# Edge-row pass: the duplicate-weight column is folded into the edge tiles and the scatter-add matmul, and table zeroing is spread over the main loop

A Trainium2 kernel in raw Bass, reviewed for correctness before it was run.

## The reference

~~~python
import numpy as np
import jax
import jax.numpy as jnp
def _softmax(x, axis=-1):
    return jax.nn.softmax(x, axis=axis)
def _gelu(x):
    return jax.nn.gelu(x, approximate=True)
def _silu(x):
    return jax.nn.silu(x)
def _sigmoid(x):
    return jax.nn.sigmoid(x)
def _layernorm(x, axis=-1, eps=1e-05):
    m = jnp.mean(x, axis=axis, keepdims=True)
    v = jnp.var(x, axis=axis, keepdims=True)
    return (x - m) / jnp.sqrt(v + eps)
def _scatter_add(tgt, idx, src, axis=0):
    return tgt.at[idx].add(src)
def _segment_sum(src, seg, n):
    return jax.ops.segment_sum(src, seg, n)
kernel_name = 'mk_gnn_resnorm_d2_gnn_r8_65776c'
def setup_inputs(seed: int=0):
    np.random.seed(seed)
    _w = jnp.asarray
    def _rec_inputs():
        import jax
        import jax.numpy as jnp
        _gk = jax.random.key(seed)
        x = -0.0003713 + 1 * jax.random.normal(jax.random.fold_in(_gk, 1), (6250, 128), jnp.float32)
        src = jax.random.randint(jax.random.fold_in(_gk, 2), (100000,), 0, 6250, jnp.int32)
        dst = jnp.minimum((6250 * jax.random.uniform(jax.random.fold_in(_gk, 3), (100000,)) ** 2.0).astype(jnp.int32), 49999)
        _o = jnp.argsort(dst, stable=True)
        src = src[_o]
        dst = dst[_o]
        edge_attr_128 = 2.93046e-05 + 1.00006 * jax.random.normal(jax.random.fold_in(_gk, 11), (100000, 128), jnp.float32)
        edge_attr_16 = 0.000268479 + 0.999861 * jax.random.normal(jax.random.fold_in(_gk, 12), (100000, 16), jnp.float32)
        edge_weight = jax.random.uniform(jax.random.fold_in(_gk, 14), (100000,), jnp.float32, 0.0, 9.99999)
        return (x, src, dst, edge_attr_128, edge_attr_16, edge_weight)
    x, src, dst, edge_attr_128, edge_attr_16, edge_weight = _rec_inputs()
    def _L0_gnn_setup():
        import jax, jax.numpy as jnp
        import numpy as np
        N_NODES = 12500
        N_EDGES = 80000
        HIDDEN = 128
        FILTERS = 128
        RADIAL = 50
        CUTOFF = 10.0
        def _linear_params(key, d_in, d_out):
            kw, kb = jax.random.split(key)
            bound = 1.0 / np.sqrt(d_in)
            W = jax.random.uniform(kw, (d_in, d_out), jnp.float32, -bound, bound)
            b = jax.random.uniform(kb, (d_out,), jnp.float32, -bound, bound)
            return (W, b)
        def _gaussian_smearing(d):
            offsets = jnp.linspace(0.0, CUTOFF, RADIAL, dtype=d.dtype)
            coeff = -0.5 / (offsets[1] - offsets[0]) ** 2
            diff = d[:, None] - offsets[None, :]
            return jnp.exp(coeff * diff * diff)
        key = jax.random.key(seed)
        ks = jax.random.split(key, 12)
        x = jax.random.normal(ks[0], (N_NODES, HIDDEN), jnp.float32)
        edge_index = jax.random.randint(ks[1], (2, N_EDGES), 0, N_NODES, jnp.int64 if jax.config.jax_enable_x64 else jnp.int32)
        edge_attr = jax.random.normal(ks[2], (N_EDGES, 16), jnp.float32)
        distances = jax.random.uniform(ks[3], (N_EDGES,), jnp.float32, 0.0, CUTOFF)
        Wm1, bm1 = _linear_params(ks[4], 2 * HIDDEN + RADIAL, FILTERS)
        Wm2, bm2 = _linear_params(ks[5], FILTERS, FILTERS)
        Wm3, bm3 = _linear_params(ks[6], FILTERS, HIDDEN)
        Wu1, bu1 = _linear_params(ks[7], 2 * HIDDEN, HIDDEN)
        Wu2, bu2 = _linear_params(ks[8], HIDDEN, HIDDEN)
        Wi1, bi1 = _linear_params(ks[9], HIDDEN, HIDDEN)
        Wi2, bi2 = _linear_params(ks[10], HIDDEN, HIDDEN)
        return {'x': x, 'edge_index': edge_index, 'edge_attr': edge_attr, 'distances': distances, 'Wm1': Wm1, 'bm1': bm1, 'Wm2': Wm2, 'bm2': bm2, 'Wm3': Wm3, 'bm3': bm3, 'Wu1': Wu1, 'bu1': bu1, 'Wu2': Wu2, 'bu2': bu2, 'Wi1': Wi1, 'bi1': bi1, 'Wi2': Wi2, 'bi2': bi2}
    _L0_gnn_all = _L0_gnn_setup()
    _L0_gnn_in = {k: v for k, v in _L0_gnn_all.items() if k in ('Wm1', 'bm1', 'Wm2', 'bm2', 'Wm3', 'bm3', 'Wu1', 'bu1', 'Wu2', 'bu2', 'Wi1', 'bi1', 'Wi2', 'bi2')}
    del _L0_gnn_all
    def _L1_gnn_setup():
        import jax, jax.numpy as jnp
        import numpy as np
        C = 1.0
        MIN_NORM = 1e-15
        BALL_EPS = 0.004
        def _norm(v):
            return jnp.maximum(jnp.linalg.norm(v, axis=-1, keepdims=True), MIN_NORM)
        def artanh(y):
            return jnp.arctanh(jnp.clip(y, -1.0 + 1e-07, 1.0 - 1e-07))
        def logmap0(p, c):
            sqrt_c = c ** 0.5
            pn = _norm(p)
            return p / (sqrt_c * pn) * artanh(sqrt_c * pn)
        def expmap0(u, c):
            sqrt_c = c ** 0.5
            un = _norm(u)
            return jnp.tanh(sqrt_c * un) * u / (sqrt_c * un)
        def proj(x, c):
            xn = _norm(x)
            maxnorm = (1.0 - BALL_EPS) / c ** 0.5
            return jnp.where(xn > maxnorm, x / xn * maxnorm, x)
        key = jax.random.key(seed)
        k1, k2, k3, k4 = jax.random.split(key, 4)
        N, E, F = (12500, 80000, 128)
        x = 0.01 * jax.random.normal(k1, (N, F), dtype=jnp.float32)
        adj = jax.random.randint(k2, (2, E), 0, N, dtype=jnp.int64)
        edge_attr = jax.random.normal(k3, (E, F), dtype=jnp.float32)
        att_w = jax.random.normal(k4, (1, 3 * F), dtype=jnp.float32) * (1.0 / np.sqrt(3 * F))
        att_b = jnp.zeros((1,), dtype=jnp.float32)
        return {'x': x, 'adj': adj, 'edge_attr': edge_attr, 'att_w': att_w, 'att_b': att_b}
    _L1_gnn_all = _L1_gnn_setup()
    _L1_gnn_in = {k: v for k, v in _L1_gnn_all.items() if k in ('att_w', 'att_b')}
    del _L1_gnn_all
    return {'x': x, 'src': src, 'dst': dst, 'edge_attr_128': edge_attr_128, 'edge_attr_16': edge_attr_16, 'edge_weight': edge_weight, 'L0_gnn_Wm1': _L0_gnn_in['Wm1'], 'L0_gnn_bm1': _L0_gnn_in['bm1'], 'L0_gnn_Wm2': _L0_gnn_in['Wm2'], 'L0_gnn_bm2': _L0_gnn_in['bm2'], 'L0_gnn_Wm3': _L0_gnn_in['Wm3'], 'L0_gnn_bm3': _L0_gnn_in['bm3'], 'L0_gnn_Wu1': _L0_gnn_in['Wu1'], 'L0_gnn_bu1': _L0_gnn_in['bu1'], 'L0_gnn_Wu2': _L0_gnn_in['Wu2'], 'L0_gnn_bu2': _L0_gnn_in['bu2'], 'L0_gnn_Wi1': _L0_gnn_in['Wi1'], 'L0_gnn_bi1': _L0_gnn_in['bi1'], 'L0_gnn_Wi2': _L0_gnn_in['Wi2'], 'L0_gnn_bi2': _L0_gnn_in['bi2'], 'L1_gnn_att_w': _L1_gnn_in['att_w'], 'L1_gnn_att_b': _L1_gnn_in['att_b']}
def reference(x, src, dst, edge_attr_128, edge_attr_16, edge_weight, L0_gnn_Wm1, L0_gnn_bm1, L0_gnn_Wm2, L0_gnn_bm2, L0_gnn_Wm3, L0_gnn_bm3, L0_gnn_Wu1, L0_gnn_bu1, L0_gnn_Wu2, L0_gnn_bu2, L0_gnn_Wi1, L0_gnn_bi1, L0_gnn_Wi2, L0_gnn_bi2, L1_gnn_att_w, L1_gnn_att_b):
    import jax
    import jax.numpy as jnp
    def _L0_gnn_ref(x, edge_index, edge_attr, distances, Wm1, bm1, Wm2, bm2, Wm3, bm3, Wu1, bu1, Wu2, bu2, Wi1, bi1, Wi2, bi2):
        import jax, jax.numpy as jnp
        import numpy as np
        N_NODES = 12500
        N_EDGES = 80000
        HIDDEN = 128
        FILTERS = 128
        RADIAL = 50
        CUTOFF = 10.0
        def _linear_params(key, d_in, d_out):
            kw, kb = jax.random.split(key)
            bound = 1.0 / np.sqrt(d_in)
            W = jax.random.uniform(kw, (d_in, d_out), jnp.float32, -bound, bound)
            b = jax.random.uniform(kb, (d_out,), jnp.float32, -bound, bound)
            return (W, b)
        def _gaussian_smearing(d):
            offsets = jnp.linspace(0.0, CUTOFF, RADIAL, dtype=d.dtype)
            coeff = -0.5 / (offsets[1] - offsets[0]) ** 2
            diff = d[:, None] - offsets[None, :]
            return jnp.exp(coeff * diff * diff)
        silu = jax.nn.silu
        radial = _gaussian_smearing(distances)
        row, col = (edge_index[0], edge_index[1])
        edge_features = jnp.concatenate([x[row], x[col], radial], axis=-1)
        h = silu(edge_features @ Wm1 + bm1)
        h = silu(h @ Wm2 + bm2)
        messages = h @ Wm3 + bm3
        out = jax.ops.segment_sum(messages, col, num_segments=x.shape[0])
        u = silu(jnp.concatenate([x, out], axis=-1) @ Wu1 + bu1)
        u = u @ Wu2 + bu2
        u = silu(u @ Wi1 + bi1)
        return u @ Wi2 + bi2
    def _L1_gnn_ref(x, adj, edge_attr, att_w, att_b):
        import jax, jax.numpy as jnp
        import numpy as np
        C = 1.0
        MIN_NORM = 1e-15
        BALL_EPS = 0.004
        def _norm(v):
            return jnp.maximum(jnp.linalg.norm(v, axis=-1, keepdims=True), MIN_NORM)
        def artanh(y):
            return jnp.arctanh(jnp.clip(y, -1.0 + 1e-07, 1.0 - 1e-07))
        def logmap0(p, c):
            sqrt_c = c ** 0.5
            pn = _norm(p)
            return p / (sqrt_c * pn) * artanh(sqrt_c * pn)
        def expmap0(u, c):
            sqrt_c = c ** 0.5
            un = _norm(u)
            return jnp.tanh(sqrt_c * un) * u / (sqrt_c * un)
        def proj(x, c):
            xn = _norm(x)
            maxnorm = (1.0 - BALL_EPS) / c ** 0.5
            return jnp.where(xn > maxnorm, x / xn * maxnorm, x)
        N = x.shape[0]
        src, dst = (adj[0], adj[1])
        xt = logmap0(x, C)
        xs = xt[src]
        feats = jnp.concatenate([xs, xt[dst], edge_attr], axis=-1)
        adj_att = jax.nn.sigmoid(feats @ att_w.T + att_b)
        ones = jnp.ones((src.shape[0], 1), dtype=xt.dtype)
        agg_add = jax.ops.segment_sum(xs * adj_att, src, num_segments=N)
        cnt_src = jnp.maximum(jax.ops.segment_sum(ones, src, num_segments=N), 1.0)
        cnt_dst = jnp.maximum(jax.ops.segment_sum(ones, dst, num_segments=N), 1.0)
        mean_src = jax.ops.segment_sum(edge_attr, src, num_segments=N) / cnt_src
        mean_dst = jax.ops.segment_sum(edge_attr, dst, num_segments=N) / cnt_dst
        support_t = xt + agg_add + mean_src + mean_dst
        return proj(expmap0(support_t, C), C)
    edge_index = jnp.stack([src, dst])
    x = _layernorm(x + _L0_gnn_ref(x, edge_index, edge_attr_16, edge_weight, L0_gnn_Wm1, L0_gnn_bm1, L0_gnn_Wm2, L0_gnn_bm2, L0_gnn_Wm3, L0_gnn_bm3, L0_gnn_Wu1, L0_gnn_bu1, L0_gnn_Wu2, L0_gnn_bu2, L0_gnn_Wi1, L0_gnn_bi1, L0_gnn_Wi2, L0_gnn_bi2), axis=-1)
    x = _layernorm(x + _L1_gnn_ref(x, edge_index, edge_attr_128, L1_gnn_att_w, L1_gnn_att_b), axis=-1)
    return x
_drawn_inputs = setup_inputs
def setup_inputs(seed=0):
    import zlib
    import numpy as np
    out = dict(_drawn_inputs(seed))
    spreads = {}
    factors = {'edge_attr_128': 8.0,
     'edge_weight': 64.0,
     'L0_gnn_Wm1': 2.855,
     'L0_gnn_bm1': 25.737,
     'L0_gnn_bm2': 5.577,
     'L0_gnn_bu1': 26.791,
     'L0_gnn_bu2': 7.192,
     'L0_gnn_bi1': 4.473,
     'L1_gnn_att_w': 64.0}
    for name, (base, spread) in spreads.items():
        noise = np.random.default_rng([zlib.crc32(name.encode()), seed]).standard_normal(out[name].shape)
        drawn = base * np.exp(spread * noise) if base else spread * noise
        out[name] = jnp.asarray(drawn.astype(out[name].dtype))
    for name, factor in factors.items():
        out[name] = (out[name] * factor).astype(out[name].dtype)
    return out
~~~

## The kernel before

This version passed the check below.

Parts that the change does not touch are left out, as marked.

~~~python
N, E, H = 6250, 100000, 128
P = 128
NB = 49
NP = NB * P
ME = 512
M = 196
LASTB = E - ME
MASKED = (M * ME - E) // 4
TR = 6400
K = 4
RAD = 50
GRP = 4
W = 128
TOP = NP - W
NE, NGP, NOD, NST = 5, 3, 6, 5
FORCE = None
def edge0(m):
    return min(m * ME, LASTB)
class Plan:
    SEMS = {}
    def __init__(self, nc, ctx, prefix):
        self.nc, self.ctx, self.prefix = nc, ctx, prefix
        self.queues = {k: [] for k in ("pe", "act", "dve", "pool", "sp")}
        self.counts, self.owner = {}, {}
    def op(self, eng, fn, *waits, inc=None, n=1):
        if inc is not None:
            if inc not in self.counts:
                self.SEMS[self.prefix + inc] = self.ctx.enter_context(self.nc.semaphore(self.prefix + inc))
                self.counts[inc], self.owner[inc] = 0, eng
            assert self.owner[inc] == eng, inc
            self.counts[inc] += n
        self.queues[eng].append((fn, [w for w in waits if w is not None], inc, n))
        return self.at(inc) if inc is not None else None
    def at(self, inc):
# ... lines 35 to 44 left out
def gnn_kernel(nc, A, out):
# ... lines 46 to 49 left out
    ALU, ACT, AX = mybir.AluOpType, mybir.ActivationFunctionType, mybir.AxisListType
    V, S, T, G, SP = nc.vector, nc.scalar, nc.tensor, nc.gpsimd, nc.sync
    COEFF = -0.5 / (10.0 / 49.0) ** 2
    ctx = ExitStack()
    with ctx:
        pc = Plan(nc, ctx, "c_")
        op = pc.op
        def sb(name, shape, dt=f32):
            return ctx.enter_context(nc.sbuf_tensor(name, shape, dt))
        def dr(name, shape, dt=f32):
            return nc.dram_tensor(name, shape, dt, kind="Internal").ap()
# ... lines 61 to 78 left out
        banks = [ctx.enter_context(nc.psum_tensor(f"bank{i}", [P, 512], f32)) for i in range(8)]
# ... lines 80 to 134 left out
        assert ra.off <= 2 * NP
        stg = [ring.take([2, 2, 3 * H], bf16) for _ in range(NST)]
        stf = [ring.take([2, 256]) for _ in range(NST)]
        ring.off = 0
        def load(dst, src, eng="sp", name="ld"):
            e = {"sp": SP, "act": S}[eng]
            return op(eng, lambda: e.dma_start(dst, src), inc=f"{name}_{eng}", n=16)
        z0 = op("dve", lambda: V.memset(zerof, 0.0), inc="z0")
        zr = op("dve", lambda: V.memset(rows[64:128, :, 1, :], 0), inc="zr")
        for t, v in ((wc[0][:, :], 0.0), (wc[1][:, :], 0.0), (bias3[:, :, :], 0.0), (bm2r[:, :, :], 0.0), (zerob[:, :], 0.0),
                     (onesb[:, :], 1.0), (ones1, 1.0), (bt[:, :, :], 0.0)):
            z1 = op("dve", lambda t=t, v=v: V.memset(t, v), inc="z0")
        for j, nm in enumerate(("bm1", "bm2", "bu1", "bi2")):
            load(brow[0:1, j, :], A["L0_gnn_" + nm].rearrange("(o f) -> o f", o=1), name="brow")
        load(cst[:, :], A["consts"], "act", "cst")
        for u, name in enumerate(("src", "dst")):
            a = A[name]
            for r, (e0, n, p0, j) in enumerate(((0, P, 0, 0), (P * ME, 67, 0, 1), (LASTB, 1, 67, 1))):
                op("sp", lambda a=a, u=u, e0=e0, n=n, p0=p0, j=j: SP.dma_start(
                    rows[p0:p0 + n, u, j, :], a[e0:e0 + n * ME].rearrange("(m e) -> m e", e=ME)), zr, inc="ri" + name, n=16)
        full = NB - 1
        zx = op("dve", lambda: V.memset(x_sb[96:128, full, :], 0.0), inc="z0")
        for b0 in range(0, full, 12):
            op("act", lambda b0=b0: S.dma_start(x_sb[:, b0:b0 + 12, :],
                                                A["x"][b0 * P:(b0 + 12) * P, :].rearrange("(b p) f -> p b f", p=P)),
               inc="lx", n=16)
        op("act", lambda: S.dma_start(x_sb[0:N - full * P, full, :], A["x"][full * P:N, :]), zx, inc="lx", n=16)
        load(wm1a[:, :, :], A["L0_gnn_Wm1"][0:256, :].rearrange("(a p) f -> p a f", p=P))
        load(wm3, A["L0_gnn_Wm3"])
        load(wu1[:, :, :], A["L0_gnn_Wu1"].rearrange("(a p) f -> p a f", p=P))
        load(wu2, A["L0_gnn_Wu2"])
        load(wi1, A["L0_gnn_Wi1"])
        for j, nm in enumerate(("bm3", "bu2", "bi1")):
            load(bcol[:, j:j + 1], A["L0_gnn_" + nm].rearrange("(p o) -> p o", o=1))
        load(wm2[:, :], A["L0_gnn_Wm2"])
        load(wi2[:, :], A["L0_gnn_Wi2"])
        load(attw[:, :, :].rearrange("p a f -> p (a f)"), A["L1_gnn_att_w"].to_broadcast([P, 3 * H]))
        load(attb[:, :], A["L1_gnn_att_b"].rearrange("(o f) -> o f", o=1).to_broadcast([P, 1]))
        for i in range(2):
            op("sp", lambda i=i: SP.dma_start(wc[i][64 * i:64 * i + RAD, :], A["L0_gnn_Wm1"][256:256 + RAD, :]), z1,
               inc="ld_sp", n=16)
        wld, cld = pc.at("ld_sp"), pc.at("cst_act")
        def zero_tables(pl, k):
            for i in range(K):
                for j in range(5):
                    v = tabs[k][i].rearrange("(p r) c -> p (r c)", p=P)[:, j * 1280:(j + 1) * 1280]
                    z = pl.op("sp", lambda v=v: SP.dma_start(
                        v.rearrange("p (a f) -> p a f", f=H),
                        zerof.rearrange("p (o f) -> p o f", o=1).to_broadcast([P, 10, H])), z0, inc="tz", n=16)
            return z
        op("dve", lambda: V.tensor_copy(identb[:, :], ident), cld, inc="c0")
        c0 = op("dve", lambda: V.tensor_copy(iotab[:, :], iota), inc="c0")
        cur, t = brow.rearrange("o a f -> o (a f)"), None
        for k in range(3):
            c1 = op("dve", lambda k=k, cur=cur: V.tensor_copy(bpart[0:1, k, :], cur), t, pc.at("brow_sp"), inc="c1")
            if k < 2:
                nxt = bres[0:1, k, :]
                t = op("dve", lambda k=k, cur=cur, nxt=nxt: V.tensor_tensor(nxt, cur, bpart[0:1, k, :], ALU.subtract), c1,
                       inc="c1")
                cur = nxt
        for k in range(3):
            b3 = op("sp", lambda k=k: SP.dma_start(bias3[k:k + 1, :, :].rearrange("o a f -> o (a f)"), bpart[0:1, k, :]),
                    c1, z1, inc="b3", n=16)
        tcp = {}
        nt = 0
        for u, (k, name) in enumerate((("s", "src"), ("d", "dst"))):
            ri = pc.at("ri" + name)
            r = rows[:, u]
            op("dve", lambda r=r: V.tensor_single_scalar(rlo, r, 127, ALU.bitwise_and), ri, tcp.get("cv"), inc="r0")
            d0 = op("dve", lambda r=r: V.tensor_single_scalar(rhi, r, 7, ALU.logical_shift_right), inc="r0")
            op("dve", lambda: V.tensor_copy(rlf, rlo), d0, tcp.get("pe"), inc="r0")
# ... lines 206 to 217 left out
        cols0 = pc.at("r1")
        w = op("dve", lambda: V.scalar_tensor_tensor(out=mds[:, :, :], in0=hi["s"][:, :, :], scalar=128.0,
                                                     in1=lo["s"][:, :, :], op0=ALU.mult, op1=ALU.add), cols0, inc="r2")
        w2 = op("dve", lambda: V.scalar_tensor_tensor(out=rel[:, :, :], in0=hi["d"][:, :, :], scalar=128.0,
                                                      in1=lo["d"][:, :, :], op0=ALU.mult, op1=ALU.add), inc="r2")
        w = op("dve", lambda: V.tensor_copy(gis[:, :, :], mds[:, :, :]), w, inc="r2")
        w = op("dve", lambda: V.tensor_scalar(mds[:, :, :], mds[:, :, :], dummy, None, ALU.subtract), w, inc="r2")
        op("dve", lambda: V.memset(mds[0:MASKED, :, M - 1], 0.0), w, inc="r2")
        for t in (lo["s"], hi["s"], lo["d"], hi["d"]):
            cols = op("dve", lambda t=t: V.memset(t[0:MASKED, :, M - 1], -1.0), w2, inc="r2")
        op("dve", lambda: V.tensor_reduce(mn, rows[:, 1], AX.X, ALU.min), pc.at("ridst"), inc="r3")
        d = op("dve", lambda: V.tensor_reduce(mx, rows[:, 1], AX.X, ALU.max), inc="r3")
        d = op("dve", lambda: V.tensor_scalar(bs, mn, float(TOP), None, ALU.min), d, inc="r3")
        op("dve", lambda: V.tensor_copy(bsr, bs.rearrange("p (a o) -> p a o", o=1).to_broadcast([P, 2, P])), d, inc="r3")
        d = op("dve", lambda: V.tensor_tensor(mx, mx, bs, ALU.subtract), d, inc="r3")
# ... lines 233 to 307 left out
        op("pe", lambda: T.matmul(banks[7][:, 0:NB], zerob[:, 0:P], zerob[:, 0:NB], start=True, stop=False,
                                  skip_group_check=True), wready, inc="acc0")
        def tail_norm(pl, state):
            def dv(fn, *w):
                state["dv"] = pl.op("dve", fn, state.get("dv"), *w, inc="nd")
# ... lines 313 to 320 left out
        def log_scale(dv, ac):
# ... lines 322 to 332 left out
            for c in (1 / 5, 1 / 3, 1.0):
                dv(lambda: V.tensor_tensor(nb[6][:, :], nb[6][:, :], nb[5][:, :], ALU.mult))
                dv(lambda c=c: V.tensor_scalar(nb[6][:, :], nb[6][:, :], c, None, ALU.add))
            dv(lambda: V.tensor_scalar(nb[5][:, :], nb[4][:, :], 0.0625, None, ALU.is_lt))
            dv(lambda: V.tensor_tensor(nb[6][:, :], nb[6][:, :], nb[3][:, :], ALU.subtract))
            dv(lambda: V.tensor_tensor(nb[6][:, :], nb[6][:, :], nb[5][:, :], ALU.mult))
            dv(lambda: V.tensor_tensor(nb[3][:, :], nb[3][:, :], nb[6][:, :], ALU.add))
            for j in range(2):
                dv(lambda j=j: V.tensor_tensor(ab[j][:, :], ab[j][:, :], nb[3][:, :], ALU.mult))
                for k in range(3):
                    dv(lambda j=j, k=k: V.tensor_copy(abp[:, j, k, :], ab[j][:, :]))
                    if k < 2:
                        dv(lambda j=j, k=k: V.tensor_tensor(ab[j][:, :], ab[j][:, :], abp[:, j, k, :], ALU.subtract))
        def image_scale(dv, ac):
            d = dv(lambda: V.tensor_scalar(nb[1][:, :], nb[1][:, :], 1e-30, None, ALU.max))
            a = ac(lambda: S.activation(nb[2][:, :], nb[1][:, :], ACT.Sqrt), d)
            a = ac(lambda: S.activation(nb[4][:, :], nb[2][:, :], ACT.Tanh), a)
            dv(lambda: V.reciprocal(nb[5][:, :], nb[2][:, :]), a)
            dv(lambda: V.tensor_tensor(nb[5][:, :], nb[5][:, :], nb[4][:, :], ALU.mult))
            dv(lambda: V.tensor_scalar(nb[4][:, :], nb[4][:, :], 1e-15, None, ALU.max))
            dv(lambda: V.reciprocal(nb[4][:, :], nb[4][:, :]))
            dv(lambda: V.tensor_scalar(nb[4][:, :], nb[4][:, :], 0.996, 1.0, ALU.mult, ALU.min))
            dv(lambda: V.tensor_tensor(nb[5][:, :], nb[5][:, :], nb[4][:, :], ALU.mult))
        def radial_load(pl, g, wb, free):
            h = GRP // 2
            for half in range(2):
                for c in range(h):
                    e0 = edge0(g * GRP + half * h + c)
                    t = pl.op("sp", lambda half=half, c=c, e0=e0: SP.dma_start(
                        wb[64 * half:64 * half + 64, c, :],
                        A["edge_weight"][e0:e0 + ME].rearrange("(o e) -> o e", o=1).to_broadcast([64, ME])), free,
                        inc=f"wb{g % 2}", n=16)
            return t
        def radial_square(pl, wb, loaded):
            return pl.op("act", lambda: S.activation(wb, wb, ACT.Square, bias=noff), loaded, inc="rsq")
        def radial(pl, wb, rd, a, free):
            return pl.op("act", lambda: S.activation(rd.rearrange("p c (s e) -> p c e s", s=4),
                                                     wb.rearrange("p c (e s) -> p c e s", s=4), ACT.Exp, scale=COEFF), a, free,
                         inc="rex")
        pf = Plan(nc, ctx, "f_")
        fo = pf.op
        rx.off = rt.off = ra.off = ring.off = 0
        gp = [rx.take([4, 3 * H], bf16) for _ in range(NGP)]
        rad = [rx.take([2, ME]) for _ in range(2)]
        wbc = [rx.take([2, ME]) for _ in range(2)]
        qw = [ring.take([3 * H], bf16) for _ in range(3)]
        ea = [ring.take([4, H]) for _ in range(NE)]
        prod = ring.take([4, H])
        ohd = [ring.take([4, W]) for _ in range(NOD)]
        ohl = [ring.take([4, P], bf16) for _ in range(4)]
        ohh = [ring.take([4, P], bf16) for _ in range(4)]
        ohtd = [ring.take([4, P], bf16) for _ in range(3)]
        ohts = [ring.take([8, P], bf16) for _ in range(2)]
        ohlf = [ring.take([4, P]) for _ in range(2)]
        sel = [ring.take([4, P]) for _ in range(2)]
        idf = ring.take([4])
        idx = [ring.take([4], i32) for _ in range(3)]
        mk = ring.take([4, 52])
        oha = [ring.take([4, NB]) for _ in range(2)]
        lg, at = [ring.take([4]) for _ in range(2)], [ring.take([4]) for _ in range(2)]
        bwin = [ring.take([4], bf16) for _ in range(3)]
        at0 = ring.off
        h1 = [ring.take([ME]) for _ in range(2)]
        val = [ring.take([4, H]) for _ in range(2)]
        ring.off = at0
        nu, nt_, nz, nr = [[ring.take([2, H]) for _ in range(2)] for _ in range(4)]
        assert ring.off == at0 + 2048
        rs = [ring.take([4, H]) for _ in range(3)]
        tch = [ra.t[:, i * 2048:(i + 1) * 2048].rearrange("p (k b f) -> p k b f", k=K, b=4) for i in range(3)]
        sup = xT.rearrange("p (b f) -> p b f", b=NB)
        TN = M + 6
        N5 = TN + 29
        PLAIN = N5 + 17 + 3 - M
        items = [("A", m) for m in range(M)] + [("B", m) for m in range(PLAIN)]
        late = 0
        for m in range(PLAIN, M):
            items.append(("BA", m))
            while late * (M - PLAIN) < PLAIN * (m - PLAIN + 1):
                items.append(("T", late))
                late += 1
        k = {}
        free = {}
        tz = zero_tables(pf, "s")
        def base(e, m):
            return e.value_load(baser[0:1, m:m + 1], min_val=0, max_val=TOP)
        z = fo("pool", lambda: G.memset(ra.t[:, :], 0.0), b3, *start, inc="zacc")
        for r in range(4):
            fo("dve", lambda r=r: V.memset(ohh[r], 0.0), *start, *tabdone, inc="zh")
            zh = pf.at("zh")
            k["ohh", r - 4] = fo("dve", lambda r=r: V.memset(ohh[r][:, :, NB:NB + 3], 1.0), zh, inc="zh")
        def prefetch(i):
            if i >= len(items) or items[i][0] == "T":
                return
            m = items[i][1]
            e0, v = edge0(m), ea[i % NE]
            k["ea", i] = fo("sp", lambda: SP.dma_start(
                v, A["edge_attr_128"][e0:e0 + ME, :].rearrange("(p s) f -> p s f", s=4)), *tabdone,
                *k.get(("eafree", i - NE), ()), inc=f"ea{i % NE}", n=16)
        def gather(i):
            if i >= len(items) or items[i][0] != "A":
                return
            m, v, q = items[i][1], gp[i % NGP], qw[i % 3]
            k["qw", i] = fo("sp", lambda: SP.dma_start(q, qtab[bass.ds(base(SP, m), W), :]), *tabdone,
                            k.get(("h1p", i - 3)), inc=f"qw{i % 3}", n=16)
            for s in range(4):
                k["gp", i] = fo("pool", lambda s=s: G.indirect_dma_start(
                    out=v[:, s, :], out_offset=None, in_=ptab[:, :],
                    in_offset=bass.IndirectOffsetOnAxis(ap=gis[:, s, m:m + 1], axis=0)),
                    cols, *tabdone, pc.at("xt"), k.get(("h1p", i - NGP)), inc=f"gp{i % NGP}", n=16)
        def s0(i):
            kind, m = items[i]
            src = "d" if kind == "A" else "s"
            if kind == "A":
                v = ea[i % NE]
                k["dot"] = fo("dve", lambda: V.tensor_tensor(prod, v, attw[:, 2:3, :].to_broadcast([P, 4, H]), ALU.mult),
                              k["ea", i], k.get("ce"), inc="dot")
                k["eafree", i] = [k["dot"]]
            elif kind in ("BA", "T"):
                q = bwin[i % 3]
                k["bw", i] = fo("sp", lambda: SP.dma_start(q, btab[bass.ds(base(SP, m), W), :]), k["btab"],
                                k.get(("gat", i - 3)), inc=f"bw{i % 3}", n=16)
            o, l, h = ohd[i % NOD], ohl[i % 4], ohh[i % 4]
            for s in range(4):
                fo("dve", lambda s=s: V.tensor_scalar(l[:, s, :], iotab[:, :], lo[src][:, s, m:m + 1], None, ALU.is_equal),
                   *k.get(("olfree", i - 4), ()), inc="ol")
            k["oh", i] = fo("dve", lambda: V.tensor_tensor(
                h[:, :, 0:NB], iota[:, 0:NB].rearrange("p (o b) -> p o b", o=1).to_broadcast([P, 4, NB]),
                hi[src][:, :, m:m + 1].to_broadcast([P, 4, NB]), ALU.is_equal), k.get(("ohh", i - 4)),
                *k.get(("ohhfree", i - 4), ()), inc="ol")
            for s in range(4):
                k["od", i] = fo("dve", lambda s=s: V.tensor_scalar(o[:, s, :], iota, rel[:, s, m:m + 1], None, ALU.is_equal),
                                k.get(("odfree", i - NOD)), *start, inc="od")
            if kind == "A":
                k["ce"] = fo("dve", lambda: V.tensor_reduce(ce[:, :, m], prod, AX.X, ALU.add), k["dot"], inc="ce")
        def s1(i):
            kind, m = items[i]
            o, l, h = ohd[i % NOD], ohl[i % 4], ohh[i % 4]
            if kind != "A":
                bk = banks[1][:, :].bitcast(bf16).rearrange("p (a e) -> p a e", a=8)
                n = 4 if kind == "T" else 8
                for s in range(n):
                    w = l[:, s, :] if s < 4 else h[:, s - 4, :]
                    p = fo("pe", lambda s=s, w=w: T.transpose(bk[:, s, :], w, identb[:, :]), k["oh", i], free.get(1), inc="ots")
                ot = ohts[i % 2]
                free[1] = k["ots", i] = fo("act", lambda: S.copy(ot[:, 0:n, :], bk[:, 0:n, :]), p, k.get(("otsfree", i - 2)),
                                           inc="otsc")
            if kind != "B":
# ... lines 480 to 483 left out
                od = ohtd[i % 3]
                free[3] = k["otd", i] = fo("act", lambda: S.copy(od.rearrange("p s e -> p (s e)"), banks[3][:, :]), p2,
                                           k.get(("otdfree", i - 3)), inc="otdc")
            if kind != "T":
                bank, c0_ = (banks[7], 0) if kind == "A" else (banks[0], 0)
                for s in range(4):
                    p = fo("pe", lambda s=s: T.matmul(bank[:, c0_:c0_ + NB], l[:, s, :], h[:, s, 0:NB], start=False, stop=False,
                                                      skip_group_check=True), k["oh", i], inc="cnt")
            k["olfree", i] = [p]
            k["ohhfree", i] = [p]
# ... lines 494 to 498 left out
        def s2(i):
# ... lines 500 to 534 left out
            if kind != "B":
                bw = bwin[i % 3]
                for s in range(4):
                    for u in range(3):
                        fo("pe", lambda s=s, u=u: T.matmul(banks[7][:, s * 52:s * 52 + NB], ot[:, s, :], abp[:, 0, u, :],
                                                           start=(s == 0 and u == 0), stop=(u == 2), skip_group_check=True),
                           k["ots", i], k["abp"], free.get(7), inc="gat")
                for s in range(4):
                    p = fo("pe", lambda s=s: T.matmul(banks[7][:, s * 52 + NB:s * 52 + 52], od[:, s, :], bw[:, 0:3],
                                                      start=False, stop=True, skip_group_check=True), k["otd", i], k["bw", i],
                           inc="gat")
                k["otsfree", i] = k["otdfree", i] = k["gat", i] = p
                lgi = lg[i % 2]
                free[7] = d = fo("dve", lambda: V.tensor_tensor(mk, banks[7][:, 0:208].rearrange("p (s b) -> p s b", s=4),
                                                                h[:, :, 0:52], ALU.mult), p, k.get("mkr"), inc="mk")
                k["mkr"] = d = fo("dve", lambda: V.tensor_reduce(lgi, mk, AX.X, ALU.add), d, k.get(("at", i - 2)), inc="mk")
                k["lg", i] = fo("dve", lambda: V.tensor_tensor(lgi, lgi, ce[:, :, m], ALU.add), d, inc="mk")
        def s2b(i):
            if items[i][0] not in ("BA", "T"):
                return
            lgi, ati, oi, h = lg[i % 2], at[i % 2], oha[i % 2], ohh[i % 4]
            k["at", i] = fo("act", lambda: S.activation(ati, lgi, ACT.Sigmoid, bias=attb[:, :]), k["lg", i],
                            k.get(("oha", i - 2)), inc="at")
            k["oha", i] = fo("dve", lambda: V.tensor_tensor(
                oi, h[:, :, 0:NB], ati.rearrange("p (s o) -> p s o", o=1).to_broadcast([P, 4, NB]), ALU.mult), k["at", i],
                k.get(("smm", i - 2)), inc="oha")
            k["ohhfree", i] = k.get(("ohhfree", i), []) + [k["oha", i]]
        def s3(i):
            kind, m = items[i]
            if kind == "A":
                hh, v, bi = h1[i % 2], val[i % 2], (2, 6)[i % 2]
                bk = banks[bi]
                fo("pe", lambda: T.matmul(bk[:, :], onesb[:, :], bm2r[:, :, :].rearrange("p s f -> p (s f)"), start=True,
                                          stop=False, skip_group_check=True), free.get(bi), inc="h2p")
                for s in range(4):
                    p = fo("pe", lambda s=s: T.matmul(bk[:, s * P:(s + 1) * P], hh[:, s * P:(s + 1) * P], wm2[:, :],
                                                      start=False, stop=True, skip_group_check=True), k["h1", i], inc="h2p")
                k["h2p", i] = p
                free[bi] = k["h2", i] = fo("act", lambda: S.activation(v.rearrange("p s f -> p (s f)"), bk[:, :], ACT.Silu),
                                          p, k.get(("w", i - 2)), inc="h2")
                return
            if kind == "T":
                return
            v, o, sl, r, ix = ea[i % NE], ohd[i % NOD], sel[i % 2], rs[state["nsc"] % 3], idx[state["nsc"] % 3]
            j = state["nsc"]
            state["nsc"] += 1
            for s in range(4):
                fo("pe", lambda s=s: T.matmul(banks[4][:, 0:W], v[:, s, :], o[:, s, :], start=(s == 0), stop=(s == 3),
                                              skip_group_check=True), k["ea", i], k["od", i], *free.get(4, ()), inc="rp")
            for s in range(4):
                fo("pe", lambda s=s: T.matmul(banks[4][:, 128 + s:129 + s], sl[:, s, :], wcol, start=False, stop=True,
                                              skip_group_check=True), k["sel", i], inc="rp")
            p1 = pf.at("rp")
            for s in range(4):
                p = fo("pe", lambda s=s: T.matmul(banks[5][:, s * P:(s + 1) * P], sl[:, s, :], v[:, s, :], start=(s == 0),
                                                  stop=True, skip_group_check=True), free.get(5), inc="rp")
            k["rp", i] = k["odfree", i] = p
            k["eafree", i] = [p]
            gone = [k.get(("sc", j - 3, s)) for s in range(4)]
            free[5] = a = fo("act", lambda: S.copy(r.rearrange("p s f -> p (s f)"), banks[5][:, :]), p, *gone, inc="rs")
            k["idf"] = d = fo("dve", lambda: V.scalar_tensor_tensor(out=idf, in0=banks[4][:, 128:132], scalar=thr,
                                                                    in1=mds[:, :, m], op0=ALU.is_lt, op1=ALU.mult), p1,
                              k.get("idx"), inc="idf")
            k["idx"] = x = fo("dve", lambda: V.tensor_scalar(ix, idf, dummy, None, ALU.add), d, *gone, inc="idx")
            def add():
                w = acce[:, bass.ds(base(V, m), W)]
                return V.tensor_tensor(w, w, banks[4][:, 0:W], ALU.add)
            k["acce"] = e = fo("dve", add, p1, z, k.get("acce"), inc="acce")
            free[4] = [d, e]
            for s in range(4):
                tb = tabs["s"][s]
                k["sc", j, s] = fo("pool", lambda s=s, tb=tb: G.indirect_dma_start(
                    out=tb[:, :], out_offset=bass.IndirectOffsetOnAxis(ap=ix[:, s:s + 1], axis=0), in_=r[:, s, :],
                    in_offset=None, compute_op=ALU.add), a, x, tz, k.get(("sc", j - 1, s)), inc=f"sc{s}", n=16)
        def s4(i):
            kind, m = items[i]
            if kind != "A":
                return
            v, o = val[i % 2], ohd[i % NOD]
            for s in range(4):
                p = fo("pe", lambda s=s: T.matmul(banks[4][:, 0:W], v[:, s, :], o[:, s, :], start=(s == 0), stop=(s == 3)),
                       k["h2", i], *free.get(4, ()), inc="w")
            k["w", i] = k["wlast"] = k["odfree", i] = p
        def s4b(i):
            m = items[i][1]
            if items[i][0] != "A":
                return
            def add():
                w = acch[:, bass.ds(base(V, m), W)]
                return V.tensor_tensor(w, w, banks[4][:, 0:W], ALU.add)
            k["acch"] = d = fo("dve", add, k["w", i], z, k.get("acch"), inc="acch")
            free[4] = [d]
        def s4s(i):
            if items[i][0] in ("BA", "T"):
                f, oi = ohlf[i % 2], oha[i % 2]
                for s in range(4):
                    k["smm", i] = k["sdone"] = fo("pe", lambda s=s: T.matmul(
                        banks[0][:, 98:147], f[:, s, :], oi[:, s, :], start=False, stop=False, skip_group_check=True),
                        k["olf", i], k["oha", i], inc="smm")
        pairs = [list(range(2 * j, min(2 * j + 2, NB))) for j in range(25)]
        def n0(j):
            bl = pairs[j]
            for u, b in enumerate(bl):
                fo("pe", lambda u=u, b=b: T.matmul(banks[3][:, u * P:(u + 1) * P], xT[:, b * P:(b + 1) * P], wu1[:, 0, :],
                                                   start=(u == 0), stop=False, skip_group_check=True), free.get(3), k["acch"],
                   inc="n0")
                fo("pe", lambda u=u: T.matmul(banks[3][:, u * P:(u + 1) * P], onesb[:, :], bias3[:, 2, :], start=False,
                                              stop=False, skip_group_check=True), inc="n0")
                p = fo("pe", lambda u=u, b=b: T.matmul(banks[3][:, u * P:(u + 1) * P], acch[:, b * P:(b + 1) * P], w31[:, :],
                                                       start=False, stop=True, skip_group_check=True), inc="n0")
            t = nz[j % 2]
            for u, b in enumerate(bl):
                d = fo("dve", lambda u=u, b=b: V.scalar_tensor_tensor(
                    out=t[:, u, :], in0=vbc[:, :], scalar=acc[:, 1, b:b + 1], in1=banks[3][:, u * P:(u + 1) * P], op0=ALU.mult,
                    op1=ALU.add), p, k["cntd"], k.get(("nu", j - 2)), k["wlast"], inc="nz")
            free[3] = d
            o, n = nu[j % 2], len(bl)
            k["nu", j] = fo("act", lambda: S.activation(o[:, 0:n, :], t[:, 0:n, :], ACT.Silu), d, k.get(("n1", j - 2)),
                            inc="nu")
        def n1(j):
# ... lines 655 to 694 left out
        def nodes(t):
            if t == TN:
                k["cntd"] = fo("dve", lambda: V.tensor_copy(acc[:, 1, :], banks[7][:, 0:NB]), pf.at("cnt"), inc="cntd")
                free[7] = k["cntd"]
                for b0 in range(0, full, 12):
                    fo("sp", lambda b0=b0: SP.dma_start(x_sb[:, b0:b0 + 12, :], A["x"][b0 * P:(b0 + 12) * P, :].rearrange(
                        "(b p) f -> p b f", p=P)), k["h1p", M - 1], k["rad", M // GRP - 1], inc="x", n=16)
                zz = fo("dve", lambda: V.memset(x_sb[96:128, full, :], 0.0), k["h1p", M - 1], k["rad", M // GRP - 1],
                        inc="cntd")
                k["x"] = fo("sp", lambda: SP.dma_start(x_sb[0:N - full * P, full, :], A["x"][full * P:N, :]), zz, inc="x",
                            n=16)
            for c, f in ((3, n3), (2, n2), (1, n1), (0, n0)):
# ... lines 707 to 713 left out
            if t == N5 + 17:
                log_scale(fdv, fac)
                d = k["abp"] = fdv(lambda: V.tensor_copy(bt[:, :, 0:3], abp[:, 1, :, :].rearrange("p k b -> p b k")))
                k["btab"] = fo("sp", lambda: SP.dma_start(btab.rearrange("(b p) c -> p b c", p=P), bt[:, :, :]), d, inc="bt",
                               n=16)
        def radials(t):
            g, r = divmod(t + 6, GRP)
            if r == 0 and 0 <= g < M // GRP:
                k["wb", g] = radial_load(pf, g, wbc[g % 2], k.get(("rad", g - 2)) or pc.at("xt"))
            g, r = divmod(t + 2, GRP)
            if r == 0 and 0 <= g < M // GRP:
                k["rsq", g] = radial_square(pf, wbc[g % 2], k["wb", g])
            g, r = divmod(t + 1, GRP)
            if r == 0 and 0 <= g < M // GRP:
                k["rad", g] = radial(pf, wbc[g % 2], rad[g % 2], k["rsq", g], k.get(("radused", g - 2)))
        st6, junk = sb("st6", [P, 2, 6]), prod[:, 0, :]
        neg4 = sb("neg4", [P, 1])
        neg4z = fo("dve", lambda: V.memset(neg4[:, :], -4.0), inc="neg4")
        ni = len(items)
        ATT, ROW, ALL = ("BA", "T"), ("B", "BA"), ("A", "B", "BA", "T")
        STAGES = ((6, ("A",), s4), (3, ATT, s3c), (0, ALL, s0), (6, ("A",), s4b), (3, ROW, s3), (4, ATT, s4s), (5, ("A",), s3), (3, ATT, s2b),
                  (3, ("A",), s2), (2, ("B", "BA", "T"), s2), (1, ALL, s1))
        for t in range(-6, ni + 7):
            for c, kinds, f in STAGES:
                if 0 <= t - c < ni and items[t - c][0] in kinds:
                    f(t - c)
            nodes(t)
            radials(t)
            if t + 1 >= 0:
                prefetch(t + 1)
            if t >= 0:
                gather(t)
        dv, ac, rstd = fdv, fac, frstd
        state["dv"] = pf.at("acce")
        dv(lambda: V.tensor_copy(acc[:, 0, :], banks[0][:, 0:NB]), pf.at("cnt"), pf.at("smm"), k.get("idx"), k.get("mkr"))
        dv(lambda: V.tensor_scalar(rcnt[:, :, :], acc[:, 0:2, :], 1.0, None, ALU.max))
        dv(lambda: V.reciprocal(rcnt[:, :, :], rcnt[:, :, :]))
        dv(lambda: V.tensor_scalar(acc[:, 2, :], banks[0][:, 98:147], 1.0, None, ALU.add))
        dv(lambda: V.tensor_tensor(nb[3][:, :], nb[3][:, :], acc[:, 2, :], ALU.mult))
        ready = state["dv"]
        sq = None
        sdone = [k["sc", M - 1, s] for s in range(4)]
        for q in range(13):
            n = min(4, NB - 4 * q)
            tc_ = tch[q % 3]
            for i in range(K):
                tt = fo("sp", lambda i=i, q=q, n=n, tc_=tc_: SP.dma_start(
                    tc_[:, i, 0:n, :], tabs["s"][i][4 * q * P:(4 * q + n) * P, :].rearrange("(b p) f -> p b f", p=P)),
                    *sdone, ready, k.get(("tc", q - 3)), inc=f"tc{q % 3}", n=16)
            bk, bd = banks[1 + q % 2], banks[5 + q % 2]
# ... lines 764 to 772 left out
            for u in range(n):
                b = 4 * q + u
                d = fo("dve", lambda u=u, b=b, bd=bd: V.tensor_scalar(sup[:, b, :], bd[:, u * P:(u + 1) * P],
                                                                      rcnt[:, 1, b:b + 1], None, ALU.mult), p2, inc="f1")
            k["fm", q] = d
            for u in range(n):
                b = 4 * q + u
                e = fo("dve", lambda u=u, b=b: V.scalar_tensor_tensor(
                    out=sup[:, b, :], in0=x_sb[:, b, :], scalar=nb[3][:, b:b + 1], in1=sup[:, b, :], op0=ALU.mult, op1=ALU.add),
                    d, inc="f1")
            for u in range(n):
                b = 4 * q + u
                k["fs", q] = e2 = fo("dve", lambda u=u, b=b, bk=bk: V.scalar_tensor_tensor(
                    out=sup[:, b, :], in0=bk[:, u * P:(u + 1) * P], scalar=rcnt[:, 0, b:b + 1], in1=sup[:, b, :], op0=ALU.mult,
                    op1=ALU.add), p, e, inc="f1")
            for u in range(n):
                b = 4 * q + u
# ... lines 790 to 845 left out
_INS = ['x', 'src', 'dst', 'edge_attr_128', 'edge_weight', 'L0_gnn_Wm1', 'L0_gnn_bm1', 'L0_gnn_Wm2', 'L0_gnn_bm2',
# ... lines 847 to 861 left out
def kernel(**inputs):
# ... lines 863 to 868 left out
    for name in _INS + ["consts"]:
        a = consts() if name == "consts" else _np.ascontiguousarray(inputs[name])
        arrays[f"in_{name}"] = a
        args[name] = nc.dram_tensor(f"in_{name}", a.shape, _mybir.dt.from_np(a.dtype), kind="ExternalInput").ap()
    out = nc.dram_tensor("out_0", (6250, 128), _mybir.dt.float32, kind="ExternalOutput").ap()
# ... lines 874 to 877 left out
~~~

## The change

Each edge tile gets a 129th column holding the constant `wcol`, so the `sel` matmul that merges rows with equal source also yields the weight sum that picks one writer per row. This removes four one-column matmuls per tile. The four results no longer fit one PSUM bank, so three go to bank 5 and the fourth to bank 6; ScalarE copies both to `rs`, and the winner test reads the sum from SBUF. The twenty DMAs that zero the scatter tables are issued one every four trips of the main loop instead of all at the start.

~~~diff
--- before.py
+++ after.py
@@ -173,16 +173,14 @@
         for i in range(2):
             op("sp", lambda i=i: SP.dma_start(wc[i][64 * i:64 * i + RAD, :], A["L0_gnn_Wm1"][256:256 + RAD, :]), z1,
                inc="ld_sp", n=16)
         wld, cld = pc.at("ld_sp"), pc.at("cst_act")
-        def zero_tables(pl, k):
-            for i in range(K):
-                for j in range(5):
-                    v = tabs[k][i].rearrange("(p r) c -> p (r c)", p=P)[:, j * 1280:(j + 1) * 1280]
-                    z = pl.op("sp", lambda v=v: SP.dma_start(
-                        v.rearrange("p (a f) -> p a f", f=H),
-                        zerof.rearrange("p (o f) -> p o f", o=1).to_broadcast([P, 10, H])), z0, inc="tz", n=16)
-            return z
+        def table_zeros(k):
+            def piece(i, j):
+                v = tabs[k][i].rearrange("(p r) c -> p r c", p=P)[:, j * 10:(j + 1) * 10, :]
+                return lambda pl: pl.op("sp", lambda: SP.dma_start(
+                    v, zerof.rearrange("p (o f) -> p o f", o=1).to_broadcast([P, 10, H])), z0, inc="tz", n=16)
+            return [piece(i, j) for i in range(K) for j in range(5)]
         op("dve", lambda: V.tensor_copy(identb[:, :], ident), cld, inc="c0")
         c0 = op("dve", lambda: V.tensor_copy(iotab[:, :], iota), inc="c0")
         cur, t = brow.rearrange("o a f -> o (a f)"), None
         for k in range(3):
@@ -375,9 +373,9 @@
         gp = [rx.take([4, 3 * H], bf16) for _ in range(NGP)]
         rad = [rx.take([2, ME]) for _ in range(2)]
         wbc = [rx.take([2, ME]) for _ in range(2)]
         qw = [ring.take([3 * H], bf16) for _ in range(3)]
-        ea = [ring.take([4, H]) for _ in range(NE)]
+        ea = [ring.take([4, H + 1]) for _ in range(NE)]
         prod = ring.take([4, H])
         ohd = [ring.take([4, W]) for _ in range(NOD)]
         ohl = [ring.take([4, P], bf16) for _ in range(4)]
         ohh = [ring.take([4, P], bf16) for _ in range(4)]
@@ -396,9 +394,9 @@
         val = [ring.take([4, H]) for _ in range(2)]
         ring.off = at0
         nu, nt_, nz, nr = [[ring.take([2, H]) for _ in range(2)] for _ in range(4)]
         assert ring.off == at0 + 2048
-        rs = [ring.take([4, H]) for _ in range(3)]
+        rs = [ring.take([4, H + 1]) for _ in range(3)]
         tch = [ra.t[:, i * 2048:(i + 1) * 2048].rearrange("p (k b f) -> p k b f", k=K, b=4) for i in range(3)]
         sup = xT.rearrange("p (b f) -> p b f", b=NB)
         TN = M + 6
         N5 = TN + 29
@@ -411,9 +409,12 @@
                 items.append(("T", late))
                 late += 1
         k = {}
         free = {}
-        tz = zero_tables(pf, "s")
+        for v in ea:
+            wready5 = fo("dve", lambda v=v: V.tensor_copy(v[:, :, H:H + 1], wcol.rearrange(
+                "p (o b) -> p o b", o=1).to_broadcast([P, 4, 1])), *start, *tabdone, inc="wv")
+        zeroing = table_zeros("s")
         def base(e, m):
             return e.value_load(baser[0:1, m:m + 1], min_val=0, max_val=TOP)
         z = fo("pool", lambda: G.memset(ra.t[:, :], 0.0), b3, *start, inc="zacc")
         for r in range(4):
@@ -425,9 +426,9 @@
                 return
             m = items[i][1]
             e0, v = edge0(m), ea[i % NE]
             k["ea", i] = fo("sp", lambda: SP.dma_start(
-                v, A["edge_attr_128"][e0:e0 + ME, :].rearrange("(p s) f -> p s f", s=4)), *tabdone,
+                v[:, :, 0:H], A["edge_attr_128"][e0:e0 + ME, :].rearrange("(p s) f -> p s f", s=4)), *tabdone,
                 *k.get(("eafree", i - NE), ()), inc=f"ea{i % NE}", n=16)
         def gather(i):
             if i >= len(items) or items[i][0] != "A":
                 return
@@ -443,9 +444,9 @@
             kind, m = items[i]
             src = "d" if kind == "A" else "s"
             if kind == "A":
                 v = ea[i % NE]
-                k["dot"] = fo("dve", lambda: V.tensor_tensor(prod, v, attw[:, 2:3, :].to_broadcast([P, 4, H]), ALU.mult),
+                k["dot"] = fo("dve", lambda: V.tensor_tensor(prod, v[:, :, 0:H], attw[:, 2:3, :].to_broadcast([P, 4, H]), ALU.mult),
                               k["ea", i], k.get("ce"), inc="dot")
                 k["eafree", i] = [k["dot"]]
             elif kind in ("BA", "T"):
                 q = bwin[i % 3]
@@ -578,35 +579,36 @@
             v, o, sl, r, ix = ea[i % NE], ohd[i % NOD], sel[i % 2], rs[state["nsc"] % 3], idx[state["nsc"] % 3]
             j = state["nsc"]
             state["nsc"] += 1
             for s in range(4):
-                fo("pe", lambda s=s: T.matmul(banks[4][:, 0:W], v[:, s, :], o[:, s, :], start=(s == 0), stop=(s == 3),
+                fo("pe", lambda s=s: T.matmul(banks[4][:, 0:W], v[:, s, 0:H], o[:, s, :], start=(s == 0), stop=(s == 3),
                                               skip_group_check=True), k["ea", i], k["od", i], *free.get(4, ()), inc="rp")
-            for s in range(4):
-                fo("pe", lambda s=s: T.matmul(banks[4][:, 128 + s:129 + s], sl[:, s, :], wcol, start=False, stop=True,
-                                              skip_group_check=True), k["sel", i], inc="rp")
             p1 = pf.at("rp")
             for s in range(4):
-                p = fo("pe", lambda s=s: T.matmul(banks[5][:, s * P:(s + 1) * P], sl[:, s, :], v[:, s, :], start=(s == 0),
-                                                  stop=True, skip_group_check=True), free.get(5), inc="rp")
+                dst = banks[5][:, s * (H + 1):(s + 1) * (H + 1)] if s < 3 else banks[6][:, 0:H + 1]
+                p = fo("pe", lambda s=s, dst=dst: T.matmul(dst, sl[:, s, :], v[:, s, :], start=(s in (0, 3)), stop=True,
+                                                           skip_group_check=True), k["sel", i], wready5, free.get(5 if s < 3 else 6),
+                       inc="rp")
             k["rp", i] = k["odfree", i] = p
             k["eafree", i] = [p]
             gone = [k.get(("sc", j - 3, s)) for s in range(4)]
-            free[5] = a = fo("act", lambda: S.copy(r.rearrange("p s f -> p (s f)"), banks[5][:, :]), p, *gone, inc="rs")
-            k["idf"] = d = fo("dve", lambda: V.scalar_tensor_tensor(out=idf, in0=banks[4][:, 128:132], scalar=thr,
-                                                                    in1=mds[:, :, m], op0=ALU.is_lt, op1=ALU.mult), p1,
-                              k.get("idx"), inc="idf")
-            k["idx"] = x = fo("dve", lambda: V.tensor_scalar(ix, idf, dummy, None, ALU.add), d, *gone, inc="idx")
+            free[5] = fo("act", lambda: S.copy(r[:, 0:3, :].rearrange("p s f -> p (s f)"), banks[5][:, 0:3 * (H + 1)]), p,
+                         *gone, k.get(("idf", j - 3)), inc="rs")
+            free[6] = a = fo("act", lambda: S.copy(r[:, 3, :], banks[6][:, 0:H + 1]), inc="rs")
             def add():
                 w = acce[:, bass.ds(base(V, m), W)]
                 return V.tensor_tensor(w, w, banks[4][:, 0:W], ALU.add)
             k["acce"] = e = fo("dve", add, p1, z, k.get("acce"), inc="acce")
-            free[4] = [d, e]
+            k["idf", j] = d = fo("dve", lambda: V.scalar_tensor_tensor(
+                out=idf.rearrange("p (s o) -> p s o", o=1), in0=r[:, :, H:H + 1], scalar=thr, in1=mds[:, :, m:m + 1],
+                op0=ALU.is_lt, op1=ALU.mult), a, k.get("idx"), inc="idf")
+            k["idx"] = x = fo("dve", lambda: V.tensor_scalar(ix, idf, dummy, None, ALU.add), d, *gone, inc="idx")
+            free[4] = [e]
             for s in range(4):
                 tb = tabs["s"][s]
                 k["sc", j, s] = fo("pool", lambda s=s, tb=tb: G.indirect_dma_start(
-                    out=tb[:, :], out_offset=bass.IndirectOffsetOnAxis(ap=ix[:, s:s + 1], axis=0), in_=r[:, s, :],
-                    in_offset=None, compute_op=ALU.add), a, x, tz, k.get(("sc", j - 1, s)), inc=f"sc{s}", n=16)
+                    out=tb[:, :], out_offset=bass.IndirectOffsetOnAxis(ap=ix[:, s:s + 1], axis=0), in_=r[:, s, 0:H],
+                    in_offset=None, compute_op=ALU.add), a, x, k["tz"], k.get(("sc", j - 1, s)), inc=f"sc{s}", n=16)
         def s4(i):
             kind, m = items[i]
             if kind != "A":
                 return
@@ -738,8 +740,10 @@
                 if 0 <= t - c < ni and items[t - c][0] in kinds:
                     f(t - c)
             nodes(t)
             radials(t)
+            if 8 <= t < 8 + 4 * len(zeroing) and t % 4 == 0:
+                k["tz"] = zeroing[(t - 8) // 4](pf)
             if t + 1 >= 0:
                 prefetch(t + 1)
             if t >= 0:
                 gather(t)
~~~

## The check

The check is the build for the chip, then a run in the instruction-level simulator with its race detector on. The run must end, and the outputs must be finite and agree with the reference within bounds. The ways it can end:

A. it passes
B. a data race: two accesses to the same memory (SBUF, PSUM or DRAM) that nothing orders, a PSUM bank conflict among them
C. a semaphore race: a wait that different increments can meet, or an increment or clear that is not ordered with a wait and can change what the wait sees
D. deadlock or hang: instructions wait on each other for ever, whether the build finds the cycle, the simulator stops, or the run times out
E. NaN or inf turns up in an output or on the way
F. wrong values: finite, but they differ from the reference by more than the check allows
G. a read of memory that was never written or still holds another tile's data, or an access out of bounds
H. the build refuses the kernel: no space, an operand or instruction that the hardware rules do not allow, or a check of the builder such as low-precision accumulation
I. the chip stops the program with an error

## The review, before the run

Order of risk: bank 6 sharing, `ea`/`rs` layout, `rs` reuse, deferred zeroing, space.

**Bank 6.** Edge messages also use it: `bi = (2, 6)[i % 2]` with `free.get(bi)`. Row items run `s3` at offset 3 and A items at offset 5, so they interleave.
- t=198: A 193 takes bank 6 and sets `free[6]` to its Silu.
- t=199: row 196 waits on that Silu, then sets `free[6] = a`.
- t=200: row 197 waits on 196's copy; A 195 then waits on 197's copy.
- t=201: row 198 waits on A 195's Silu.

Each user waits on the previous reader. Node stages `n1` to `n3` are not shown and run from t=203 to about 230, inside the row phase. They are safe if they follow the same `free` discipline as `n0`. This is the place that deserves the least trust.

In the tail, `banks[5 + q % 2]` holds transposes of `acce`; the matmuls fed by `tch` use `banks[1 + q % 2]`. The `tch` loads wait on `sdone`, and each scatter waits on `a`, the second copy. `ready` comes after a DVE step that waits on the last `idx`, which is behind `a`, so both banks are likely drained before the tail writes them.

**Accumulation bits.** Bank 5 holds columns 0:129, 129:258 and 258:387, which is 1548 of 2048 bytes. `start=(s in (0, 3))` clears bank 5 once and bank 6 once. s=1 and s=2 then find their bits clear and overwrite, as the Trainium skill's "PSUM — Partial Sum Buffer" describes. Bank 4 now holds only 0:W, so `free[4] = [e]` covers its one reader.

**Edge tiles.** Column H is written once by DVE under `*start, *tabdone`. The prefetch writes only `v[:, :, 0:H]`, so the bytes are disjoint and the constant survives every reload. PE waits on `wready5` for the column, and already waited on `k["ea", i]` in the preceding `acce` matmuls. `eafree` and `odfree` are the last `rp` matmul, after all reads of `v` and `o`. Every byte of `v[:, s, :]` is written before it is read.

**`rs`.** The first copy waits on `p`, on `gone` (scatters j-3) and on `k.get(("idf", j - 3))`. Those are all readers of that slot. The second copy has no wait of its own but follows the first on ScalarE, and `p` covers the bank 6 matmul. `idf` waits on `a`, and `idx` waits on `idf`. The scatter waits on `a` and `x` and sends `r[:, s, 0:H]`, without the weight column.

**Shapes.** `idf` as [P,4,1], `r[:, :, H:H + 1]` and `mds[:, :, m:m + 1]` agree. `r[:, 0:3, :]` flattens to 387 contiguous words, matching the bank slice. `wcol` is [P,1] and broadcasts to [P,4,1].

**Zeroing.** `table_zeros` gives 4×5=20 pieces at t=8, 12, ..., 84. The first scatter is built at t=199, so `k["tz"]` is by then the full count of 320. The slice `[:, j * 10:(j + 1) * 10, :]` covers 50 rows per partition, 6400 in all, as before. `zerof` is now read later. Pool's `z` memset and the visible `rx` and `ring` writers never waited on `tz`, so it cannot have sat in the bytes they write before without a race.

**Deadlock.** Every token names an operation already appended, so there is no cycle. `wv` waits on the same things `zh` already did.

**Numerics.** The weight sum is the same fp32 product, then an fp32 copy. Masked rows still give a zero sum and the dummy index. DVE's order of `acce` before `idf` changes no value.

**Space.** `ea` adds 20 words and `rs` adds 12, 128 bytes per partition. The pf ring grows from about 16830 to 16862 words. Its size is not shown, so refusal is possible but unlikely. An unshown user of `rs` or `ea` as exactly [4, H] would also break.

Chances: A 76, B 9, C 1, D 2, E 1, F 4, G 2, H 5, I 0.
Forecast: A.

## The result

The version passed the check.

## An earlier try

An earlier version of this change failed with a data race:

~~~text
PsumBankConflict: PSUM bank conflict (core 0): DVE READ(bank4) and the earlier PE WRITE(bank4) both use PSUM bank 4, partitions 0-31, and nothing orders them: the earlier instruction is PE instruction #6683 and engine DVE is only synchronized with PE instructions through #6679. Two engines may not access one 2048-byte PSUM bank within the same 32-partition quadrant at the same time, reads included and whether or not their bytes overlap (here partitions 0-127 on PE and 0-127 on DVE): the bank is one single-ported RAM per partition and the hardware does not arbitrate. On trn2 the NEFF runs to completion and NRT reports TRAINIUM_NC_ERROR_TYPE_PSUM_COLLISION (NRT_EXEC_COMPLETED_WITH_ERR, code 1004), a colliding read can return corrupted data and a colliding Activation or DVE write is mostly dropped; measured for every pairing of a PE write, an Activation read or write and a DVE read or write in one block, clean across quadrants and across banks. Order the two with a semaphore wait, or put them on different banks. (neuron-cc's scheduler fences such pairs, in a pass concourse does not run; Tile serializes the accesses to each PSUM bank.)
[cut]
~~~

From that version to this one:

~~~diff
--- before.py
+++ after.py
@@ -578,37 +578,37 @@
                 return
             v, o, sl, r, ix = ea[i % NE], ohd[i % NOD], sel[i % 2], rs[state["nsc"] % 3], idx[state["nsc"] % 3]
             j = state["nsc"]
             state["nsc"] += 1
             for s in range(4):
                 fo("pe", lambda s=s: T.matmul(banks[4][:, 0:W], v[:, s, 0:H], o[:, s, :], start=(s == 0), stop=(s == 3),
                                               skip_group_check=True), k["ea", i], k["od", i], *free.get(4, ()), inc="rp")
             p1 = pf.at("rp")
             for s in range(4):
-                dst = banks[5][:, s * (H + 1):(s + 1) * (H + 1)] if s < 3 else banks[4][:, W:W + H + 1]
-                p = fo("pe", lambda s=s, dst=dst: T.matmul(dst, sl[:, s, :], v[:, s, :], start=(s == 0), stop=True,
-                                                           skip_group_check=True), k["sel", i], wready5, free.get(5),
+                dst = banks[5][:, s * (H + 1):(s + 1) * (H + 1)] if s < 3 else banks[6][:, 0:H + 1]
+                p = fo("pe", lambda s=s, dst=dst: T.matmul(dst, sl[:, s, :], v[:, s, :], start=(s in (0, 3)), stop=True,
+                                                           skip_group_check=True), k["sel", i], wready5, free.get(5 if s < 3 else 6),
                        inc="rp")
             k["rp", i] = k["odfree", i] = p
             k["eafree", i] = [p]
             gone = [k.get(("sc", j - 3, s)) for s in range(4)]
             free[5] = fo("act", lambda: S.copy(r[:, 0:3, :].rearrange("p s f -> p (s f)"), banks[5][:, 0:3 * (H + 1)]), p,
                          *gone, k.get(("idf", j - 3)), inc="rs")
-            a = fo("act", lambda: S.copy(r[:, 3, :], banks[4][:, W:W + H + 1]), inc="rs")
+            free[6] = a = fo("act", lambda: S.copy(r[:, 3, :], banks[6][:, 0:H + 1]), inc="rs")
             def add():
                 w = acce[:, bass.ds(base(V, m), W)]
                 return V.tensor_tensor(w, w, banks[4][:, 0:W], ALU.add)
             k["acce"] = e = fo("dve", add, p1, z, k.get("acce"), inc="acce")
             k["idf", j] = d = fo("dve", lambda: V.scalar_tensor_tensor(
                 out=idf.rearrange("p (s o) -> p s o", o=1), in0=r[:, :, H:H + 1], scalar=thr, in1=mds[:, :, m:m + 1],
                 op0=ALU.is_lt, op1=ALU.mult), a, k.get("idx"), inc="idf")
             k["idx"] = x = fo("dve", lambda: V.tensor_scalar(ix, idf, dummy, None, ALU.add), d, *gone, inc="idx")
-            free[4] = [a, e]
+            free[4] = [e]
             for s in range(4):
                 tb = tabs["s"][s]
                 k["sc", j, s] = fo("pool", lambda s=s, tb=tb: G.indirect_dma_start(
                     out=tb[:, :], out_offset=bass.IndirectOffsetOnAxis(ap=ix[:, s:s + 1], axis=0), in_=r[:, s, 0:H],
                     in_offset=None, compute_op=ALU.add), a, x, k["tz"], k.get(("sc", j - 1, s)), inc=f"sc{s}", n=16)
         def s4(i):
             kind, m = items[i]
             if kind != "A":
                 return
~~~

## Which parts matter

Each of these was run through the same check:

- the change without its part at lines 379 to 400 (from `ea = [ring.take([4, H]) for _ in range(NE)]`) of the kernel before: was refused by the build ("AssertionError: tensor_copy free size mismatch: AP[0] has 384 elements per partition, AP[1] has 387 elements per partition /   line 843, in _: body("act", e) /   line 832, in body: pf.run(name, e, dict(seen))")
- the change without its part at lines 447 to 590 (from `k["dot"] = fo("dve", lambda: V.tensor_tensor(prod, v, attw[:, 2:3, :].`) of the kernel before: was refused by the build ("AssertionError: tensor_tensor free size mismatch: AP[0] has 512 elements per partition, AP[1] has 516 elements per partition /   line 847, in _: body("dve", e) /   line 833, in body: pf.run(name, e, dict(seen))")

## Why

The four summed rows are now 129 columns wide, so together they need 516 fp32 columns against 512 in a bank. Where the fourth result goes is the riskiest choice, and the earlier try decides it.

**Bank 4, the earlier try.** That version put the fourth result in `banks[4][:, W:W + H + 1]`. The `acce` addition reads `banks[4][:, 0:W]` and waits on `p1`, taken before the `sel` matmuls are queued. The detector reported DVE as synchronised through PE #6679 and the unordered write as #6683. In the code, s=3 is the fourth `sel` matmul after `p1`, and the numbers are four apart. The columns were disjoint, but the conflict is by bank and quadrant.

`free[4] = [a, e]` did not help. It holds back the next writer of bank 4, not the reader of the same trip.

Waiting on `p` in the addition would have closed only the reported pair. ScalarE's copy out of bank 4 waited on `p` too, with no order against DVE's read. The Trainium skill's "PSUM — Partial Sum Buffer" lists that read pair as a collision as well (not run).

Now, in the lines shown of the main loop, bank 4 holds only 0:W and has DVE as its only reader. `free[4] = [e]` is enough, and `p1` covers every write of the trip to that bank.

**Bank 6.** Odd A items use it for `h2p`, through `bi = (2, 6)[i % 2]` and `free.get(bi)`. The new user joins the same chain: `free.get(5 if s < 3 else 6)` before the write and `free[6] = a` after the copy. A 193 runs `s3` at t=198, row 196 at t=199, row 197 and then A 195 at t=200, row 198 at t=201. Each first matmul waits for the last reader of the bank among the users shown. Without `free[6] = a`, A 195 could write while row 197's second copy still reads (not run). Row 196 is behind A 193's Silu in any case, because `s4` of item 193 waits on `k["h2", i]` earlier in PE's queue at t=199.

**`start=(s in (0, 3))`.** In bank 4, s=3 could go without `start`, because the first `acce` matmul of the trip cleared the bank's written bits. In bank 6 no earlier matmul of the same row item does. Keeping `start=(s == 0)` would have added to an old `h2p` or an earlier row's sum: wrong sums (not run). In bank 5, s=0 clears the bank, and s=1 and s=2 overwrite; 387 columns fit.

**`rs` slots.** The weight sum is now read from SBUF by `idf`, so a slot has a new reader. `k.get(("idf", j - 3))` on the first copy covers it, beside `*gone`. The second copy follows on the same queue. `idf` waits on `a`, which stands after both copies.

**The constant column.** DVE writes it once per `ea` buffer, and `wready5` orders PE behind the last of the five. The prefetch fills only `v[:, :, 0:H]`, so reloads leave it alone. The operands of the weight sum are the same as before.

**Widths.** The two runs with a part left out show that buffers and users must change together. 384 against 387 fits a copy into an unwidened `rs`. 512 against 516 fits `prod` against a whole widened tile. Both stop in the build and say nothing about order.

**Zeroing.** Twenty pieces go out at t=8, 12, ..., 84. The first scatter is built at t=199, so `k["tz"]` stands for the full 320. A schedule running past t=199 would have let a scatter wait for a smaller count and add to rows not yet zeroed (not run).

**Not settled.** The banks of `n1` to `n3` and of most of `s2`, the tail's matmul waits and the placement of `zerof` are in lines left out. The pass covers them without showing why. No run removes `free.get(6)`, the `idf` wait or the second `start` alone, and no timing is shown.

## On a chip

The simulator pass does not show how a chip rounds the fp32 weight sum that `idf` compares with `thr`; nothing shown settles that. The Trainium skill's "DMA: Bandwidth & Descriptors" says that duplicate indices in one accumulating scatter keep only one addend on trn2, so the result rests on one winner per row, and on the row or rows that `dummy` gives the losers never being used as a result; the value of `dummy` is in lines left out.

## The review in hindsight

The forecast was right. The deciding steps were the trip-by-trip trace of bank 6, ending in "Each user waits on the previous reader", and the line "Bank 4 now holds only 0:W, so `free[4] = [e]` covers its one reader".

The second line names the property that the earlier try lacked, but it speaks only of the next writer. The other half was not spelled out: whether the `acce` addition, which waits on `p1`, is ordered with every matmul of its own trip that writes bank 4. It is, because the `sel` matmuls queued after `p1` now go to banks 5 and 6. That is the place where the earlier try raced.

The review also worked out what both `start` flags do, counted 20 pieces against a first scatter at t=199, and computed the growth of 32 words. It marked the node stages as open, which was fair, since their lines are left out.

## What to carry to other kernels

When a result outgrows its PSUM bank and spills into another, list every reader of that second bank in the same trip, on every engine, and compare its wait with the last write to the bank rather than with the columns it reads. Check also that readers on different engines are ordered with each other. A release token for the next trip does not order a reader of this trip.

When a group moves to a different bank, check again which matmul clears that bank's written bits, and put the new user into that bank's chain of waits on both sides.
